# A change to a kernel

A Trainium2 kernel in Tile. Each change is traced through the code before it is run; then its result is given, and at the end why.

## The inputs

The reference program's inputs, by name, type and shape:

~~~text
x: float32 [128, 64, 128]
cond_1024: float32 [128, 128]
ctx_1024: float32 [128, 64, 128]
L0_xcond_adaln_w: float32 [128, 768]
L0_xcond_adaln_b: float32 [768]
L0_xcond_qkv_w: float32 [128, 384]
L0_xcond_qkv_b: float32 [384]
L0_xcond_sa_proj_w: float32 [128, 128]
L0_xcond_sa_proj_b: float32 [128]
L0_xcond_q_w: float32 [128, 128]
L0_xcond_q_b: float32 [128]
L0_xcond_kv_w: float32 [128, 256]
L0_xcond_kv_b: float32 [256]
L0_xcond_ca_proj_w: float32 [128, 128]
L0_xcond_ca_proj_b: float32 [128]
L0_xcond_fc1_w: float32 [128, 512]
L0_xcond_fc1_b: float32 [512]
L0_xcond_fc2_w: float32 [512, 128]
L0_xcond_fc2_b: float32 [128]
L1_xcond_Wq: float32 [128, 128]
L1_xcond_bq: float32 [128]
L1_xcond_Wkv: float32 [128, 256]
L1_xcond_bkv: float32 [256]
L1_xcond_Wp: float32 [128, 128]
L1_xcond_bp: float32 [128]
L1_xcond_Wss_q: float32 [128, 256]
L1_xcond_bss_q: float32 [256]
L1_xcond_Wss_kv: float32 [128, 256]
L1_xcond_bss_kv: float32 [256]
L2_xcond_W_mod: float32 [128, 768]
L2_xcond_b_mod: float32 [768]
L2_xcond_W_qkv: float32 [128, 384]
L2_xcond_b_qkv: float32 [384]
L2_xcond_W_proj: float32 [128, 128]
L2_xcond_b_proj: float32 [128]
L2_xcond_W_qc: float32 [128, 128]
L2_xcond_b_qc: float32 [128]
L2_xcond_W_kvc: float32 [128, 256]
L2_xcond_b_kvc: float32 [256]
L2_xcond_W_cproj: float32 [128, 128]
L2_xcond_b_cproj: float32 [128]
L2_xcond_W_mlp1: float32 [128, 512]
L2_xcond_b_mlp1: float32 [512]
L2_xcond_W_mlp2: float32 [512, 128]
L2_xcond_b_mlp2: float32 [128]
L3_xcond_ln_gamma: float32 [128]
L3_xcond_ln_beta: float32 [128]
L3_xcond_Wq: float32 [128, 128]
L3_xcond_Wk: float32 [128, 128]
L3_xcond_Wv: float32 [128, 128]
L3_xcond_router_W: float32 [384, 3]
L3_xcond_router_b: float32 [3]
L3_xcond_e_w1: float32 [3, 384, 256]
L3_xcond_e_b1: float32 [3, 256]
L3_xcond_e_w2: float32 [3, 256, 128]
L3_xcond_e_b2: float32 [3, 128]
L3_xcond_gate_w1: float32 [384, 128]
L3_xcond_gate_b1: float32 [128]
L3_xcond_gate_w2: float32 [128, 128]
L3_xcond_gate_b2: float32 [128]
L3_xcond_out_w: float32 [128, 128]
L3_xcond_out_b: float32 [128]
~~~

## The kernel

This version passes the check below. Parts that the changes do not touch are left out, as marked.

~~~python
from contextlib import ExitStack
import concourse.bass as bass
import concourse.tile as tile
from concourse import mybir
from concourse.bass import ts
from concourse.masks import make_identity
from concourse._compat import with_exitstack
F32 = mybir.dt.float32
AF = mybir.ActivationFunctionType
ALU = mybir.AluOpType
AX = mybir.AxisListType
PSUM = bass.MemoryType.PSUM
P = 128
NST = 16
TT = 4
NB = 8
L = 64
NT = TT * P
# ... lines 19 to 29 left out
_ROW = {}
for _name, _n in _VECS:
    _ROW[_name] = sum(n for _, n in _VECS[: len(_ROW)])
# ... lines 33 to 45 left out
_RAW = [
    "x", "cond_1024", "ctx_1024", *_WTS,
    "L0_xcond_ca_proj_b", "L1_xcond_bp", "L2_xcond_b_cproj", "L3_xcond_router_b", "L3_xcond_e_b2",
]
@with_exitstack
def tile_kernel(ctx: ExitStack, tc: tile.TileContext, a: dict, out: bass.AP):
    nc = tc.nc
    V, S, G, T = nc.vector, nc.scalar, nc.gpsimd, nc.tensor
    cp = ctx.enter_context(tc.tile_pool(name="cp", bufs=1))
    def const(shape, name):
        return cp.tile(shape, F32, tag=name, name=name)
# ... lines 57 to 59 left out
    cond = const([P, P], "cond")
    nc.sync.dma_start(cond, a["cond_1024"])
    vec_rows = const([_NVEC, P], "vec_rows")
    nc.scalar.dma_start(vec_rows, a["vecs"])
    mask = const([P, 4], "mask")
    nc.scalar.dma_start(mask, a["mask"])
    w = {}
    def load_weights(prefix, pool=cp):
        for name, (k, n) in _WTS.items():
            if name.startswith(prefix):
                t = pool.tile([P, k, n], F32, tag=name, name=name)
                src = a[name]
                if len(src.shape) == 3:
                    src = src.rearrange("e c n -> (e c) n")
                nc.sync.dma_start(t, src.rearrange("(k p) n -> p k n", p=P))
                w[name] = t
    xs = [const([P, TT, P], f"x{s}") for s in range(NST)]
    def load_groups(which):
        for s in which:
            nc.sync.dma_start(xs[s], x_d[s])
    load_weights("L0_xcond_adaln")
    load_groups((0, 1))
    load_weights(("L0_xcond_qkv", "L0_xcond_sa"))
    load_groups((2, 3))
    load_weights(("L0_xcond_q_", "L0_xcond_kv", "L0_xcond_ca", "L0_xcond_f"))
    load_groups(range(4, NST))
    load_weights("L1")
    load_weights("L2")
    load_weights(("L3_xcond_W", "L3_xcond_r", "L3_xcond_g", "L3_xcond_o"))
    row_bias = {}
    for name, n in (("L0_xcond_ca_proj_b", P), ("L1_xcond_bp", P), ("L2_xcond_b_cproj", P), ("L3_xcond_router_b", 3)):
        t = const([P, n], name)
        nc.scalar.dma_start(t, a[name].rearrange("(o n) -> o n", o=1).broadcast_to([P, n]))
        row_bias[name] = t
    e_b2 = const([3, P], "e_b2")
    nc.scalar.dma_start(e_b2, a["L3_xcond_e_b2"])
    ident = const([P, P], "ident")
# ... lines 97 to 112 stand in the diff
    scT = const([P, P], "scT")
    mods = {}
    def col(name, i=0):
# ... lines 116 to 181 stand in the diff
        return t.rearrange("p (b l) -> p b l", b=NB)
    ctx_rs = {eps: const([P, NST, TT], f"ctx_rs{i}") for i, eps in enumerate((1e-5, 1e-6))}
    ctx_nb = {eps: const([P, NST, TT], f"ctx_nb{i}") for i, eps in enumerate((1e-5, 1e-6))}
    def stats(pool, src, mv):
        st = pool.tile([P, TT, 6], F32, tag="st", name="st")
        for t in range(TT):
            V.bn_stats(st[:, t, :], src[:, t, :])
# ... lines 189 to 193 left out
    def power(rs, mv, eps):
        G.tensor_scalar(rs, mv[:, :, 1], eps, 1.0, ALU.add, ALU.mult)
        G.tensor_tensor(rs, rs, nhalf, ALU.pow)
        return rs
    def stats_of(pool, src, eps):
        mv = pool.tile([P, TT, 2], F32, tag="mv", name="mv")
        stats(pool, src, mv)
        return mv, inv_std(pool, mv, eps)
    def transposed(psum, src):
        ps = psum.tile([P, 512], F32, tag="mm", name="psT")
        for t in range(TT):
            T.transpose(ps[:, ts(t, P)], src[:, t, :], ident)
        return ps
    def modulated(pool, ps, name, scale, shift, s, tag="xm"):
        xm = pool.tile([P, NT], F32, tag=tag, name=tag)
        V.tensor_tensor(by_batch(xm), by_batch(ps), mod(name, scale, s), ALU.mult)
        G.tensor_tensor(by_batch(xm), by_batch(xm), mod(name, shift, s), ALU.add)
        return xm
    def modulated_by_act(pool, ps, name, scale, shift, s, tag="xm"):
        xm = pool.tile([P, NT], F32, tag=tag, name=tag)
        for b in range(NB):
            k = NB * s + b
            S.activation(
                xm[:, ts(b, L)], ps[:, ts(b, L)], AF.Identity,
                bias=mods[name][:, shift, k : k + 1], scale=mods[name][:, scale, k : k + 1],
            )
        return xm
    def normed_by_pool(pool, src, mv, rs, tag):
        nmu = pool.tile([P, TT], F32, tag="nmu" + tag, name="nmu")
        G.tensor_scalar(nmu, mv[:, :, 0], -1.0, 0.0, ALU.mult, ALU.add)
        xn = pool.tile([P, TT, P], F32, tag=tag, name=tag)
        for t in range(TT):
            G.tensor_scalar(
                xn[:, t, :], src[:, t, :], nmu[:, t : t + 1], rs[:, t : t + 1], ALU.add, ALU.mult
            )
        return xn
    def copied(pool, ps, tag):
        t = pool.tile([P, NT], F32, tag=tag, name=tag)
        S.copy(t, ps)
        return t
    turn = [0]
    def prepare(pools, at):
        pool, psum = pools[:2]
        s, layer = at["s"], at["layer"]
        eps = 1e-5 if layer == "L1c" else 1e-6
        cross = layer[2] == "c"
        if cross:
            c = pool.tile([P, TT, P], F32, tag="c", name="c", bufs=3)
            nc.sync.dma_start(c, ctx_d[s])
        yield
        mv, rs = stats_of(pool, xs[s], eps)
        yield
        xn = normed_by_pool(pool, xs[s], mv, rs, "xn")
# ... lines 247 to 253 stand in the diff
                        bias=ctx_nb[eps][:, s, t : t + 1], scale=ctx_rs[eps][:, s, t : t + 1],
                    )
        yield
        if layer == "L1c":
            kv_in = modulated_by_act(pool, transposed(psum, cn), "L1_xcond_Wss_kv", 0, 1, s, "cm")
        elif cross:
            kv_in = copied(pool, transposed(psum, cn), "cm")
        else:
            q_in = kv_in = modulated_by_act(pool, transposed(psum, xn), at["wmod"], 1, 0, s)
# ... lines 263 to 265 left out
        elif layer == "L1c":
            q_in = modulated(pool, transposed(psum, xn), "L1_xcond_Wss_q", 0, 1, s)
        else:
            q_in = copied(pool, transposed(psum, xn), "xm")
        yield
        pk = psum.tile([P, 512], F32, tag="mm", name="pk")
        T.matmul(pk, at["wk"], kv_in, start=True, stop=True)
        kT = pool.tile([P, NT], F32, tag="kT", name="kT")
        S.activation(kT, pk, AF.Identity, bias=at["bk"])
        i = turn[0] % 2
        turn[0] += 1
        vbd = vbds[i]
        kbd = pool.tile([P, 4, NB, L], F32, tag="kbd", name="kbd")
        for j in range(4):
            G.tensor_scalar(
                kbd[:, j], by_batch(kT), mask[:, j : j + 1], 1.0, ALU.mult, ALU.mult
            )
        yield
        pq = psum.tile([P, 512], F32, tag="mm", name="pq")
        T.matmul(pq, at["wq"], q_in, start=True, stop=True)
        qT = pool.tile([P, NT], F32, tag="qT", name="qT")
# ... lines 287 to 289 left out
        pvv = psum.tile([P, NB, L], F32, tag="mm", name="pvv")
        for b in range(NB):
            for j in range(2):
                T.matmul(
                    pvv[ts(j, L), b, :], kv_in[:, ts(b, L)], wv_pair[:, j],
# ... lines 295 to 297 left out
        S.copy(vbd[0:L, :, :, 0:HD], pv4[0:L])
        S.copy(vbd[L:P, :, :, HD : 2 * HD], pv4[L:P])
        at.update(qT=qT, kbd=kbd, vbd=vbd)
    def scores(pools, at, u):
        pool, _, psc, _ = pools
        qT, kbd = at["qT"], at["kbd"]
        sc = psc.tile([P, 4, 512], F32, tag="sc", name="sc")
# ... lines 305 to 317 left out
        V.tensor_tensor(
            e, sc.rearrange("p g (m k) -> p (g m) k", k=L),
            mx.unsqueeze(2).broadcast_to([P, 32, L]), ALU.subtract,
        )
        return e
    def turned(pools, e, eT, gg):
        pp = pools[3].tile([P, 2, 512], F32, tag="pt", name="pp")
        e6 = e.rearrange("p (g t i j) k -> p g t i (j k)", g=4, t=2, i=2)
        for g2 in range(2):
            for i in range(2):
                for t2 in range(2):
                    for h in range(2):
                        T.transpose(
                            pp[:, h, ts(4 * g2 + 2 * i + t2, L)],
                            e6[ts(h, L), 2 * gg + g2, t2, i], ident[ts(h, L), ts(h, L)],
                        )
        S.activation(eT[:, gg], pp, AF.Exp, scale=HD ** -0.5)
    def weighted(pools, at, u, eT):
        pool, psum = pools[:2]
        po = psum.tile([P, 2, 256], F32, tag="mm", name="po")
        e7 = eT.rearrange("p a h (g i t q) -> p a h g i t q", g=2, i=2, t=2)
        for i in range(2):
            for t2 in range(2):
                for h in range(2):
                    for g in range(4):
                        T.matmul(
                            po[ts(g, 32), i, ts(2 * t2 + h, L)],
                            at["vbd"][:, 4 * u + 2 * t2 + h, 2 * g + i, :],
# ... lines 346 to 348 left out
        if u == 0:
            at["o"] = pool.tile([P, 2, NT], F32, tag="o", name="o")
        S.copy(at["o"][:, :, ts(u, 256)], po)
    def finish(pools, at):
        pool, psum = pools[:2]
        s, o = at["s"], at["o"]
        cross = at["layer"][2] == "c"
        sums = dp.tile([16, NT], F32, tag="sums", name="sums", bufs=2)
        for g in range(4):
            nc.sync.dma_start(
                sums[ts(g, 4), :].rearrange("(i j) t -> j i t", i=2),
                o[32 * g + 16 : 32 * g + 18, :, :],
            )
        rc = pool.tile([P, L], F32, tag="rc", name="rc")
        nc.sync.dma_start(rc, sums.rearrange("h (c t) -> (h c) t", t=L))
        for g in range(4):
            nc.sync.dma_start(o[32 * g + 16 : 32 * g + 32, 0, :], o[32 * g : 32 * g + 16, 1, :])
        yield
# ... lines 367 to 373 stand in the diff
            for i in range(2):
                t = pool.tile([P, TT, P], F32, tag=f"gt{i}", name="gt")
                for h in range(2):
                    r = gates[at["wp"]][i].rearrange("(s t h) c -> s h t c", t=TT, h=2)[s, h]
# ... lines 378 to 384 stand in the diff
        yield
        py = psum.tile([P, TT, P], F32, tag="mm", name="py")
        for t in range(TT):
            T.matmul(py[:, t, :], oT[:, ts(t, P)], w[at["wp"]][:, 0], start=True, stop=True)
        if cross:
            V.tensor_add(xs[s], xs[s], py)
        else:
            y = pool.tile([P, TT, P], F32, tag="y", name="y")
            V.tensor_tensor(y, py, gt[0], ALU.mult)
            G.tensor_tensor(xs[s], xs[s], y, ALU.add)
    def attend(pools, ats):
        n = len(ats)
        prep = [prepare(pools, at) for at in ats]
        fin = [finish(pools, at) for at in ats]
# ... lines 399 to 409 stand in the diff
            )
            if u == 0:
                go(prep, i + 4)
            if now:
                now["e"] = scores(pools, now["at"], now["u"])
            if last:
                last["eT"] = pools[0].tile([P, 2, 2, 512], F32, tag="eT", name="eT")
                turned(pools, last["e"], last["eT"], 0)
            if past:
                weighted(pools, past["at"], past["u"], past["eT"])
            if u == 0:
                go(fin, i - 3)
                go(prep, i + 1)
            else:
                go(prep, i + 1)
            if last:
                turned(pools, last["e"], last["eT"], 1)
            if u == 0:
                go(prep, i + 2)
                go(fin, i - 2)
                go(prep, i + 3)
            else:
                go(prep, i + 1)
                go(prep, i + 2)
# ... lines 434 to 439 stand in the diff
                "L0s": ("L0_xcond_adaln_w", "L0_xcond_qkv_w", "L0_xcond_qkv_b", "L0_xcond_sa_proj_w"),
                "L2s": ("L2_xcond_W_mod", "L2_xcond_W_qkv", "L2_xcond_b_qkv", "L2_xcond_W_proj"),
            }[layer]
            m = w[wqkv][:, 0]
            return dict(
                s=s, layer=layer, wmod=wmod, wp=wp, wq=m[:, 0:P], bq=col(bqkv, 0),
                wk=m[:, P : 2 * P], bk=col(bqkv, 1), wv=m[:, 2 * P : 3 * P],
            )
        wq, bq, wkv, bkv, wp = {
            "L0c": (
                "L0_xcond_q_w", "L0_xcond_q_b", "L0_xcond_kv_w", "L0_xcond_kv_b",
                "L0_xcond_ca_proj_w",
            ),
            "L1c": ("L1_xcond_Wq", "L1_xcond_bq", "L1_xcond_Wkv", "L1_xcond_bkv", "L1_xcond_Wp"),
            "L2c": (
                "L2_xcond_W_qc", "L2_xcond_b_qc", "L2_xcond_W_kvc", "L2_xcond_b_kvc",
                "L2_xcond_W_cproj",
            ),
        }[layer]
        m = w[wkv][:, 0]
        return dict(
# ... lines 461 to 475 stand in the diff
        stats(pool, c, mv)
        nmu = pool.tile([P, TT], F32, tag="nmuc", name="nmuc")
        G.tensor_scalar(nmu, mv[:, :, 0], -1.0, 0.0, ALU.mult, ALU.add)
# ... lines 479 to 499 stand in the diff
            V.scalar_tensor_tensor(
                by_batch(d["y"]), by_batch(d["py"]), col(b2), mod(wmod, 5, d["s"]),
                ALU.add, ALU.mult,
            )
        def leave(d):
            pt = psum.tile([P, 512], F32, tag="mm", name="psB")
            for t in range(TT):
                T.transpose(pt[:, ts(t, P)], d["y"][:, ts(t, P)], ident)
            V.tensor_add(xs[d["s"]], xs[d["s"]], pt.rearrange("p (t c) -> p t c", t=TT))
        ds = [dict(s=s) for s in range(NST)]
# ... lines 510 to 519 stand in the diff
            go(enter, j + 1)
            go(hidden, j, 1)
            go(output, j - 1, 1)
# ... lines 523 to 661 stand in the diff
        def sb(shape, tag, bufs=2):
            return pool.tile(shape, F32, tag=tag, name=tag, bufs=bufs)
        def load(d):
            s = d["s"]
            d["c"] = sb([P, TT, P], "c", 3)
            nc.sync.dma_start(d["c"], ctx_d[s])
            d["mv"], d["rs"] = stats_of(pool, xs[s], 1e-5)
        def norm(d):
            d["xn"] = normed_by_pool(pool, xs[d["s"]], d["mv"], d["rs"], "xn")
        def nx(d):
            ps = transposed(pmm, d["xn"])
            d["nx"] = sb([P, NT], "nx", 3)
            S.activation(
                d["nx"], ps, AF.Identity, bias=col("L3_xcond_ln_beta"),
                scale=col("L3_xcond_ln_gamma"),
            )
        def context(d):
            ps = transposed(pmm, d["c"])
            d["cT"] = sb([P, NT], "cT")
# ... lines 681 to 687 stand in the diff
            ps = mm("psc")[:, : TT * L].rearrange("p (t k) -> p t k", t=TT)
            for t in range(TT):
                for h in range(2):
                    r = ts(2 * t + h, L)
                    T.matmul(ps[ts(h, L), t, :], d["qT"][:, r], d["cT"][:, r], start=True, stop=True)
            mx = sb([P, TT], "mx")
            V.tensor_reduce(mx, ps, AX.X, ALU.max)
            e = d["e"] = sb([P, TT, L], "e")
            V.tensor_tensor(e, ps, mx.unsqueeze(2).broadcast_to([P, TT, L]), ALU.subtract)
        def weights(d):
            e = d["e"]
            S.activation(e, e, AF.Exp, scale=P ** -0.5)
# ... lines 700 to 706 stand in the diff
                    pd[r, :, r], e[r], sm[r].unsqueeze(2).broadcast_to([L, TT, L]), ALU.mult
                )
        def turn_weights(d):
            ps = transposed(pmm, d["pd"])
            d["pT"] = sb([P, NT], "pT")
            S.copy(d["pT"], ps)
        def evidence(d):
            ps = mm("pu")
            for t in range(TT):
                T.matmul(
                    ps[:, ts(t, P)], d["c"][:, t, :], d["pT"][:, ts(t, P)], start=True, stop=True
                )
            d["u"] = sb([P, NT], "u", 3)
            S.copy(d["u"], ps)
        def router(d):
            ps = mm("pr")
# ... lines 723 to 735 stand in the diff
            T.transpose(ps[:, 0:P], d["lgT"].rearrange("p h l -> p (h l)"), ident)
            lv = ps[:, 0:P].rearrange("p (t e) -> p t e", t=TT)[:, :, 0:3]
            lm = sb([P, TT], "lm")
            V.tensor_reduce(lm, lv, AX.X, ALU.max)
            d["lg"] = sb([P, TT, 3], "lg")
            V.tensor_tensor(d["lg"], lv, lm.unsqueeze(2).broadcast_to([P, TT, 3]), ALU.subtract)
        def shares(d):
            lg = d["lg"]
            S.activation(lg, lg, AF.Exp)
# ... lines 745 to 751 stand in the diff
        def turn_shares(d):
            ps = mm("pp")
            T.transpose(ps[:, 0:P], d["pr"].rearrange("p t e -> p (t e)"), ident)
            d["prT"] = sb([P, P], "prT")
            S.copy(d["prT"], ps[:, 0:P])
# ... lines 757 to 772 stand in the diff
        def gate(d):
            ps = mm("pg")
            for t in range(TT):
                T.matmul(
                    ps[:, ts(t, P)], d[6][:, ts(t, P)], w["L3_xcond_gate_w2"][:, 0],
                    start=True, stop=True,
                )
# ... lines 780 to 786 stand in the diff
            d["acc"] = sb([P, TT, P], "acc")
        def output(d, t):
            po = po_pool.tile([P, 4, P], F32, tag="po", name="po")
            for ex in range(3):
# ... lines 791 to 799 stand in the diff
                V.scalar_tensor_tensor(
                    acc, po[:, ex, :], d["pr"][:, t, ex : ex + 1], acc, ALU.mult, ALU.add
                )
            V.tensor_add(acc, po[:, 3, :], acc)
        def store(d):
            acc = d["acc"]
            G.tensor_tensor(acc, acc, d["g"], ALU.mult)
            G.tensor_tensor(acc, acc, xs[d["s"]], ALU.add)
            nc.sync.dma_start(out_d[d["s"]], acc)
        ds = [dict(s=s) for s in range(NST)]
        def go(f, j, *more):
            if 0 <= j < NST:
                f(ds[j], *more)
        go(load, 0)
        go(norm, 0)
        go(load, 1)
        for j in range(-2, NST):
            a_, b_, c_ = j, j + 1, j + 2
            go(norm, c_ + 1)
# ... lines 819 to 821 left out
            go(nx, c_)
# ... lines 823 to 843 left out
    with ExitStack() as stack:
        pool = stack.enter_context(tc.tile_pool(name="wk", bufs=2))
        pmm = stack.enter_context(tc.tile_pool(name="mm", bufs=3, space=PSUM))
        ph_pool = stack.enter_context(tc.tile_pool(name="ph", bufs=3, space=PSUM))
        po_pool = stack.enter_context(tc.tile_pool(name="po", bufs=2, space=PSUM))
        with tc.manual_schedule():
            layer_3(pool, pmm, ph_pool, po_pool)
def kernel(**inputs):
# ... lines 852 to 866 left out
    shape = given["x"].shape
# ... lines 868 to 872 left out
~~~

## The check

Each version is built for the chip and then run in the instruction-level simulator with its race detector on. The run must end, and the outputs must be finite and agree with the reference within bounds. A version can fail by a data race, a semaphore race, a deadlock, NaN or inf, wrong values, a read of memory that it has not written, or a refusal by the build. The simulator fills memory that was never written with NaN and refuses most reads of bytes that still belong to an earlier tile. Tile gives a tile its slot at its first write; tiles of one tag take their slots in the order in which the code first writes them, while other ready work may be reordered; a deadlock over slots is found when the kernel is built.

## Change 1, to the kernel above

~~~diff
--- before.py
+++ after.py
@@ -97,16 +97,22 @@
     make_identity(nc, ident)
     nhalf = const([P, TT], "nhalf")
     G.memset(nhalf, -0.5)
-    masked = ExitStack()
-    mp = masked.enter_context(tc.tile_pool(name="mp", bufs=1))
+    stack = ExitStack()
+    mp = stack.enter_context(tc.tile_pool(name="mp", bufs=1))
     dp = ctx.enter_context(tc.tile_pool(name="dp", bufs=1, space=bass.MemoryType.DRAM))
-    vbds = []
-    for i in range(2):
-        t = mp.tile([P, NB, 8, 32], F32, tag=f"vbd{i}", name=f"vbd{i}")
+    pools = (
+        stack.enter_context(tc.tile_pool(name="wk", bufs=2)),
+        stack.enter_context(tc.tile_pool(name="mm", bufs=2, space=PSUM)),
+        stack.enter_context(tc.tile_pool(name="sc", bufs=1, space=PSUM)),
+        stack.enter_context(tc.tile_pool(name="pt", bufs=1, space=PSUM)),
+    )
+    def mm(name):
+        return pools[1].tile([P, 512], F32, tag="mm", name=name)
+    vbds = [mp.tile([P, NB, 8, 32], F32, tag=f"vbd{i}", name=f"vbd{i}") for i in range(2)]
+    def clear(t):
         G.memset(t, 0.0)
         G.memset(t[0:L, :, :, 16:17], 1.0)
         G.memset(t[L:P, :, :, 17:18], 1.0)
-        vbds.append(t)
     vec = const([P, _NVEC], "vec")
     vec1 = const([P, _NVEC], "vec1")
     condT = const([P, P], "condT")
@@ -116,66 +122,65 @@
         r = _ROW[name] + i
         return vec[:, r : r + 1]
     proj_bias = {}
-    def modulations(ps0, *which):
-        for wname, bname, n, scales in which:
-            m = const([P, n, P], "mod_" + wname)
-            for i in range(n):
-                pm = ps0.tile([P, 512], F32, tag="ps", name="pm")
-                T.matmul(pm[:, :P], w[wname][:, 0, ts(i, P)], scT, start=True, stop=True)
+    def modulations(wname, bname, n, scales):
+        mods[wname] = const([P, n, P], "mod_" + wname)
+        def part(which):
+            pm = mm("pm")
+            for j, i in enumerate(which):
+                T.matmul(pm[:, ts(j, P)], w[wname][:, 0, ts(i, P)], scT, start=True, stop=True)
+            for j, i in enumerate(which):
                 r = _ROW[bname] + i
                 b = (vec1 if i in scales else vec)[:, r : r + 1]
-                V.tensor_scalar_add(m[:, i, :], pm[:, :P], b)
-            mods[wname] = m
-    def folded_column(ps0, wp, bp, bv, i):
-        pb = ps0.tile([P, 512], F32, tag="ps", name="pb")
+                V.tensor_scalar_add(mods[wname][:, i, :], pm[:, ts(j, P)], b)
+        return [lambda q=q: part(range(q, min(q + 2, n))) for q in range(0, n, 2)]
+    def folded_column(wp, bp, bv, i):
+        pb = mm("pb")
         T.matmul(pb[:, 0:1], w[wp][:, 0], col(bv, i), start=True, stop=True)
         t = const([P, 1], "pb_" + wp)
         V.tensor_add(t, pb[:, 0:1], col(bp))
         proj_bias[wp] = t
     gates = {}
-    def gate_table(ps0, wmod, wp):
+    def gate_table(wmod, wp):
         table = dp.tile([2, P, P], F32, tag="gate_" + wp, name="gate_" + wp)
         rows = const([P, 2, P], "gate_rows")
         gb = const([P, P], "gate_bias")
         V.tensor_scalar_mul(gb, mods[wmod][:, 2, :], proj_bias[wp])
+        pg = mm("pg")
         for i, src in enumerate((mods[wmod][:, 2, :], gb)):
-            pg = ps0.tile([P, 512], F32, tag="ps", name="pg")
-            T.transpose(pg[:, :P], src, ident)
-            V.tensor_copy(rows[:, i, :], pg[:, :P])
+            T.transpose(pg[:, ts(i, P)], src, ident)
+        V.tensor_copy(rows, pg[:, 0 : 2 * P].rearrange("p (i c) -> p i c", i=2))
         nc.sync.dma_start(table.rearrange("i b c -> b i c"), rows)
         gates[wp] = table
-    def folded_row(ps0, wp, bp, bv):
+    def folded_row(wp, bp, bv):
         bvs = const([P, P], "bvs")
         V.tensor_copy(bvs, col(bv, 1).broadcast_to([P, P]))
-        pb = ps0.tile([P, 512], F32, tag="ps", name="pb")
+        pb = mm("pb")
         T.matmul(pb[:, :P], bvs, w[wp][:, 0], start=True, stop=True)
         V.tensor_add(row_bias[bp], row_bias[bp], pb[:, :P])
         proj_bias[wp] = row_bias[bp]
-    with tc.tile_pool(name="ps0", bufs=2, space=PSUM) as ps0:
-        pc = ps0.tile([P, 512], F32, tag="ps", name="pc")
+    def condition():
+        pc = mm("pc")
         T.transpose(pc[:, :P], cond, ident)
         V.tensor_copy(condT, pc[:, :P])
         S.activation(scT, pc[:, :P], AF.Silu)
-        pv = ps0.tile([P, 512], F32, tag="ps", name="pv")
+        pv = mm("pv")
         T.transpose(pv[:, :_NVEC], vec_rows, ident[:_NVEC, :_NVEC])
         V.tensor_copy(vec, pv[:, :_NVEC])
         V.tensor_scalar_add(vec1, vec, 1.0)
-        modulations(ps0, ("L0_xcond_adaln_w", "L0_xcond_adaln_b", 6, (1, 4)))
-        folded_column(ps0, "L0_xcond_sa_proj_w", "L0_xcond_sa_proj_b", "L0_xcond_qkv_b", 2)
-        gate_table(ps0, "L0_xcond_adaln_w", "L0_xcond_sa_proj_w")
-        folded_row(ps0, "L0_xcond_ca_proj_w", "L0_xcond_ca_proj_b", "L0_xcond_kv_b")
-    def later_layers():
-        with tc.tile_pool(name="ps0", bufs=4, space=PSUM) as ps0:
-            modulations(
-                ps0,
-                ("L1_xcond_Wss_q", "L1_xcond_bss_q", 2, (0,)),
-                ("L1_xcond_Wss_kv", "L1_xcond_bss_kv", 2, (0,)),
-                ("L2_xcond_W_mod", "L2_xcond_b_mod", 6, (1, 4)),
-            )
-            folded_column(ps0, "L2_xcond_W_proj", "L2_xcond_b_proj", "L2_xcond_b_qkv", 2)
-            gate_table(ps0, "L2_xcond_W_mod", "L2_xcond_W_proj")
-            folded_row(ps0, "L1_xcond_Wp", "L1_xcond_bp", "L1_xcond_bkv")
-            folded_row(ps0, "L2_xcond_W_cproj", "L2_xcond_b_cproj", "L2_xcond_b_kvc")
+    first_mods = modulations("L0_xcond_adaln_w", "L0_xcond_adaln_b", 6, (1, 4))
+    def first_tables():
+        folded_column("L0_xcond_sa_proj_w", "L0_xcond_sa_proj_b", "L0_xcond_qkv_b", 2)
+        gate_table("L0_xcond_adaln_w", "L0_xcond_sa_proj_w")
+        folded_row("L0_xcond_ca_proj_w", "L0_xcond_ca_proj_b", "L0_xcond_kv_b")
+    later_tables = [
+        *modulations("L1_xcond_Wss_kv", "L1_xcond_bss_kv", 2, (0,)),
+        *modulations("L1_xcond_Wss_q", "L1_xcond_bss_q", 2, (0,)),
+        *modulations("L2_xcond_W_mod", "L2_xcond_b_mod", 6, (1, 4)),
+        lambda: folded_row("L1_xcond_Wp", "L1_xcond_bp", "L1_xcond_bkv"),
+        lambda: folded_column("L2_xcond_W_proj", "L2_xcond_b_proj", "L2_xcond_b_qkv", 2),
+        lambda: gate_table("L2_xcond_W_mod", "L2_xcond_W_proj"),
+        lambda: folded_row("L2_xcond_W_cproj", "L2_xcond_b_cproj", "L2_xcond_b_kvc"),
+    ]
     def mod(name, i, s):
         return mods[name][:, i, ts(s, NB)].unsqueeze(2).broadcast_to([P, NB, L])
     def by_batch(t):
@@ -247,7 +252,7 @@
         if cross:
             cn = c
             if layer != "L0c":
-                cn = pool.tile([P, TT, P], F32, tag="cn", name="cn")
+                cn = pool.tile([P, TT, P], F32, tag="cn", name="cn", bufs=1)
                 for t in range(TT):
                     S.activation(
                         cn[:, t, :], c[:, t, :], AF.Identity,
@@ -367,7 +372,7 @@
         V.reciprocal(rc, rc)
         recs = dp.tile([16, NT], F32, tag="recs", name="recs", bufs=2)
         nc.sync.dma_start(recs.rearrange("h (c t) -> (h c) t", t=L), rc)
-        rb = pool.tile([P, NT], F32, tag="rb", name="rb")
+        rb = pool.tile([P, NT], F32, tag="rb", name="rb", bufs=1)
         nc.sync.dma_start(rb, recs.unsqueeze(1).broadcast_to([16, HD, NT]))
         if not cross:
             gt = []
@@ -378,7 +383,7 @@
                     nc.sync.dma_start(t[ts(h, L)], r.unsqueeze(0).broadcast_to([L, TT, P]))
                 gt.append(t)
         yield
-        oT = pool.tile([P, NT], F32, tag="oT", name="oT")
+        oT = pool.tile([P, NT], F32, tag="oT", name="oT", bufs=1)
         G.tensor_tensor(oT, o[:, 0, :], rb, ALU.mult)
         bias = proj_bias[at["wp"]].unsqueeze(1).broadcast_to([P, TT, P]) if cross else gt[1]
         G.tensor_tensor(xs[s], xs[s], bias, ALU.add)
@@ -399,11 +404,16 @@
         def go(gens, i):
             if 0 <= i < n:
                 next(gens[i], None)
-        for i, parts in enumerate((8, 5, 3, 2)):
-            for _ in range(parts):
+        def ahead(*which):
+            for i in which:
                 go(prep, i)
+        heads = [
+            lambda: ahead(0, 1, 2, 0, 1, 0, 1),
+            lambda: ahead(0, 0, 0, 0, 0),
+            lambda: ahead(2, 1, 1, 2, 3, 3),
+        ]
         halves = [dict(at=at, u=u) for at in ats for u in range(2)]
-        for k in range(2 * n + 6):
+        def step(k):
             i, u = divmod(k, 2)
             now, last, past = (
                 halves[k - d] if 0 <= k - d < 2 * n else None for d in range(3)
@@ -434,6 +444,7 @@
                 go(fin, i - 1)
                 go(fin, i - 2)
                 go(prep, i + 4)
+        return heads, [lambda k=k: step(k) for k in range(2 * n + 5)]
     def attention_of(s, layer):
         if layer[2] == "s":
             wmod, wqkv, bqkv, wp = {
@@ -461,15 +472,8 @@
             s=s, layer=layer, wp=wp, wq=w[wq][:, 0], bq=col(bq), wk=m[:, 0:P], bk=col(bkv, 0),
             wv=m[:, P : 2 * P],
         )
-    def mlp(wmod, w1, b1, w2, b2, beside=None):
-        with ExitStack() as stack:
-            pool = stack.enter_context(tc.tile_pool(name="wk", bufs=2))
-            psum = stack.enter_context(tc.tile_pool(name="mm", bufs=3, space=PSUM))
-            ph_pool = stack.enter_context(tc.tile_pool(name="ph", bufs=3, space=PSUM))
-            py_pool = stack.enter_context(tc.tile_pool(name="py", bufs=2, space=PSUM))
-            with tc.manual_schedule():
-                mlp_loop(pool, psum, ph_pool, py_pool, wmod, w1, b1, w2, b2, beside)
-    def measure_context(pool, s):
+    def measure_context(s):
+        pool = pools[0]
         c = pool.tile([P, TT, P], F32, tag="c", name="c", bufs=3)
         nc.sync.dma_start(c, ctx_d[s])
         mv = pool.tile([P, TT, 2], F32, tag="mvc", name="mvc")
@@ -479,21 +483,26 @@
         for eps in ctx_rs:
             rs = power(ctx_rs[eps][:, s], mv, eps)
             G.tensor_tensor(ctx_nb[eps][:, s], nmu, rs, ALU.mult)
-    def mlp_loop(pool, psum, ph_pool, py_pool, wmod, w1, b1, w2, b2, beside):
+    def mlp(wmod, w1, b1, w2, b2, beside):
+        pool, psum, psc, ppt = pools
         def measure(d):
             d["mv"], d["rs"] = stats_of(pool, xs[d["s"]], 1e-6)
         def norm(d):
             d["xn"] = normed_by_pool(pool, xs[d["s"]], d["mv"], d["rs"], "xn")
         def enter(d):
             d["xm"] = modulated(pool, transposed(psum, d["xn"]), wmod, 4, 3, d["s"])
-            d["h"] = pool.tile([P, 4, NT], F32, tag="h", name="h")
+            d["h"] = pool.tile([P, 4, NT], F32, tag="e", name="h")
         def hidden(d, f):
-            ph = ph_pool.tile([P, 512], F32, tag="ph", name="ph")
+            if f == 0:
+                d["ph"] = psc.tile([P, 4, 512], F32, tag="sc", name="ph")
+            ph = d["ph"][:, f]
             T.matmul(ph, w[w1][:, 0, ts(f, P)], d["xm"], start=True, stop=True)
             S.activation(d["h"][:, f, :], ph, AF.Gelu_apprx_tanh, bias=col(b1, f))
         def output(d, f):
             if f == 0:
-                d["py"] = py_pool.tile([P, 512], F32, tag="py", name="py")
+                if not pys:
+                    pys.append(ppt.tile([P, 2, 512], F32, tag="pt", name="py"))
+                d["py"] = pys[0][:, d["s"] % 2]
             T.matmul(d["py"], w[w2][:, f, :], d["h"][:, f, :], start=f == 0, stop=f == 3)
         def gate(d):
             d["y"] = pool.tile([P, NT], F32, tag="y", name="y")
@@ -510,10 +519,12 @@
         def go(f, j, *more):
             if 0 <= j < NST:
                 f(ds[j], *more)
-        go(measure, 0)
-        go(norm, 0)
-        go(measure, 1)
-        for j in range(-1, NST + 2):
+        pys = []
+        def head():
+            go(measure, 0)
+            go(norm, 0)
+            go(measure, 1)
+        def turn(j):
             go(norm, j + 2)
             go(hidden, j, 0)
             go(output, j - 1, 0)
@@ -523,139 +534,205 @@
             go(measure, j + 3)
             go(hidden, j, 2)
             go(output, j - 1, 2)
-            if beside and 0 <= j < NST:
-                beside(pool, j)
+            if 0 <= j < NST:
+                beside(j)
             go(hidden, j, 3)
             go(output, j - 1, 3)
             go(leave, j - 2)
             go(gate, j - 1)
-    def attention_pools(stack):
-        pool = stack.enter_context(tc.tile_pool(name="wk", bufs=2))
-        psum = stack.enter_context(tc.tile_pool(name="mm", bufs=2, space=PSUM))
-        psc = stack.enter_context(tc.tile_pool(name="sc", bufs=1, space=PSUM))
-        ppt = stack.enter_context(tc.tile_pool(name="pt", bufs=1, space=PSUM))
-        return pool, psum, psc, ppt
-    groups = range(NST)
-    with ExitStack() as stack:
-        pools = attention_pools(stack)
-        with tc.manual_schedule():
-            attend(pools, [attention_of(s, layer) for layer in ("L0s", "L0c") for s in groups])
-    later_layers()
-    mlp(
-        "L0_xcond_adaln_w", "L0_xcond_fc1_w", "L0_xcond_fc1_b", "L0_xcond_fc2_w", "L0_xcond_fc2_b",
-        measure_context,
-    )
-    with ExitStack() as stack:
-        pools = attention_pools(stack)
-        with tc.manual_schedule():
-            attend(
-                pools, [attention_of(s, layer) for layer in ("L1c", "L2s", "L2c") for s in groups]
-            )
-    masked.close()
-    keep = ctx.enter_context(tc.tile_pool(name="keep", bufs=1))
-    load_weights("L3_xcond_e", keep)
-    def kept(shape, name):
-        return keep.tile(shape, F32, tag=name, name=name)
-    g_b2 = kept([P, P], "g_b2")
-    r = _ROW["L3_xcond_gate_b2"]
-    nc.scalar.dma_start(g_b2, a["vecs"][r : r + 1, :].broadcast_to([P, P]))
-    out_b = kept([1, P], "out_b")
-    r = _ROW["L3_xcond_out_b"]
-    nc.scalar.dma_start(out_b, a["vecs"][r : r + 1, :])
-    r_b = kept([P, 1], "r_b")
-    V.memset(r_b, 0.0)
-    for t in range(TT):
-        nc.scalar.dma_start(
-            r_b[32 * t : 32 * t + 3, :], a["L3_xcond_router_b"].rearrange("(n o) -> n o", o=1)
-        )
-    three = kept([1, TT, 32], "three")
-    V.memset(three, 0.0)
-    V.memset(three[:, :, 0:3], 1.0)
-    b2p = kept([P, TT, 32], "b2p")
-    V.memset(b2p, 0.0)
-    rw = kept([P, 3, 32], "rw")
-    V.memset(rw, 0.0)
-    V.tensor_copy(rw[:, 0, 0:3], w["L3_xcond_router_W"][:, 0, :])
-    V.tensor_copy(rw[:, 2, 0:3], w["L3_xcond_router_W"][:, 2, :])
-    w_qk = kept([P, P], "w_qk")
-    w_ev = kept([P, 3, 256], "w_ev")
-    w_gev = kept([P, P], "w_gev")
-    w_2o = kept([P, 6, P], "w_2o")
-    b_2o = kept([P, TT, P], "b_2o")
-    V.memset(b_2o, 0.0)
-    ab = kept([P, 7, P], "ab")
-    ra = kept([P, NST, 2], "ra")
-    pds, prs = [], []
-    for i in range(2):
-        t = kept([P, TT, P], f"pd{i}")
-        G.memset(t, 0.0)
-        pds.append(t)
-        t = kept([P, TT, 32], f"pr{i}")
-        G.memset(t, 0.0)
-        prs.append(t)
-    with tc.tile_pool(name="ps3", bufs=2, space=PSUM) as ps3, tc.tile_pool(
-        name="tmp", bufs=2
-    ) as tmp:
-        def ps():
-            return ps3.tile([P, 512], F32, tag="ps", name="ps")
-        def turned_weight(src, tag):
-            p = ps()
-            T.transpose(p[:, :P], src, ident)
-            t = tmp.tile([P, P], F32, tag=tag, name=tag)
-            V.tensor_copy(t, p[:, :P])
-            return t
-        wqT = turned_weight(w["L3_xcond_Wq"][:, 0], "wqT")
-        wkT = turned_weight(w["L3_xcond_Wk"][:, 0], "wkT")
-        p = ps()
-        T.matmul(p[:, :P], wqT, wkT, start=True, stop=True)
-        V.tensor_copy(w_qk, p[:, :P])
-        wvT = turned_weight(w["L3_xcond_Wv"][:, 0], "wvT")
+        return head, [lambda j=j: turn(j) for j in range(-1, NST + 2)]
+    def kept(shape, name, tag=None):
+        return cp.tile(shape, F32, tag=tag or name, name=name)
+    k3 = {}
+    def l3_loads():
+        pool = pools[0]
+        e_w1 = a["L3_xcond_e_w1"].rearrange("e (k p) n -> p e k n", p=P)
+        k3["w_1"] = kept([P, 3, 256], "w_1", "L0_xcond_adaln_w")
+        k3["raw1"] = pool.tile([P, 6, 256], F32, tag="kbd", name="raw1")
         for ex in range(3):
-            p = ps()
-            T.matmul(p[:, :256], wvT, w["L3_xcond_e_w1"][:, 3 * ex + 1, :], start=True, stop=True)
-            V.tensor_copy(w_ev[:, ex, :], p[:, :256])
-        p = ps()
-        T.matmul(p[:, :P], wvT, w["L3_xcond_gate_w1"][:, 1, :], start=True, stop=True)
-        V.tensor_copy(w_gev, p[:, :P])
-        p = ps()
-        T.matmul(p[:, :3], wvT, w["L3_xcond_router_W"][:, 1, :], start=True, stop=True)
-        V.tensor_copy(rw[:, 1, 0:3], p[:, :3])
-        for q in range(6):
-            w2T = turned_weight(w["L3_xcond_e_w2"][:, q, :], "w2T")
-            p = ps()
-            T.matmul(p[:, :P], w2T, w["L3_xcond_out_w"][:, 0], start=True, stop=True)
-            V.tensor_copy(w_2o[:, q, :], p[:, :P])
-        p = ps()
-        T.transpose(p[:, :3], e_b2, ident[0:3, 0:3])
-        V.tensor_copy(b2p[:, :, 0:3], p[:, 0:3].unsqueeze(1).broadcast_to([P, TT, 3]))
-        p = ps()
+            nc.sync.dma_start(k3["raw1"][:, 2 * ex : 2 * ex + 2], e_w1[:, ex, 1:3])
+        k3["raw2"] = pool.tile([P, 6, P], F32, tag="eT", name="raw2")
+        nc.sync.dma_start(
+            k3["raw2"], a["L3_xcond_e_w2"].rearrange("e (k p) n -> p (e k) n", p=P)
+        )
+        for ex in range(3):
+            nc.sync.dma_start(k3["w_1"][:, ex], e_w1[:, ex, 0])
+        r = _ROW["L3_xcond_gate_b2"]
+        k3["g_b2"] = kept([P, P], "g_b2")
+        nc.sync.dma_start(k3["g_b2"], a["vecs"][r : r + 1, :].broadcast_to([P, P]))
+        r = _ROW["L3_xcond_out_b"]
+        k3["out_b"] = kept([1, P], "out_b")
+        nc.sync.dma_start(k3["out_b"], a["vecs"][r : r + 1, :])
+        k3["r_b"] = kept([P, 1], "r_b")
+        G.memset(k3["r_b"], 0.0)
+        for t in range(TT):
+            nc.sync.dma_start(
+                k3["r_b"][32 * t : 32 * t + 3, :],
+                a["L3_xcond_router_b"].rearrange("(n o) -> n o", o=1),
+            )
+        k3["three"] = kept([1, TT, 32], "three")
+        G.memset(k3["three"], 0.0)
+        G.memset(k3["three"][:, :, 0:3], 1.0)
+        k3["b2p"] = kept([P, TT, 32], "b2p")
+        G.memset(k3["b2p"], 0.0)
+        k3["rw"] = kept([P, 3, 32], "rw")
+        G.memset(k3["rw"], 0.0)
+        k3["b_2o"] = kept([P, TT, P], "b_2o", "L0_xcond_fc1_w")
+        G.memset(k3["b_2o"], 0.0)
+        for i in range(2):
+            k3[f"pd{i}"] = kept([P, TT, P], f"pd{i}", ("L0_xcond_fc2_w", "L0_xcond_qkv_w")[i])
+            G.memset(k3[f"pd{i}"], 0.0)
+            k3[f"pr{i}"] = kept([P, TT, 32], f"pr{i}")
+            G.memset(k3[f"pr{i}"], 0.0)
+        k3["w_qk"] = kept([P, P], "w_qk")
+        k3["w_gev"] = kept([P, P], "w_gev")
+        k3["w_ev"] = kept([P, 3, 256], "w_ev", "L2_xcond_W_mod")
+        k3["w_2o"] = kept([P, 6, P], "w_2o", "mod_L0_xcond_adaln_w")
+        k3["ab"] = kept([P, 7, P], "ab")
+        k3["ra"] = kept([P, NST, 2], "ra")
+    def l3_turned():
+        p = mm("ps")
+        for i, n in enumerate("qkv"):
+            T.transpose(p[:, ts(i, P)], w["L3_xcond_W" + n][:, 0], ident)
+        T.transpose(p[:, 3 * P : 3 * P + 3], e_b2, ident[0:3, 0:3])
+        k3["wT"] = pools[0].tile([P, 3, P], F32, tag="oT", name="wT", bufs=1)
+        V.tensor_copy(k3["wT"], p[:, 0 : 3 * P].rearrange("p (i c) -> p i c", i=3))
+        V.tensor_copy(
+            k3["b2p"][:, :, 0:3], p[:, 3 * P : 3 * P + 3].unsqueeze(1).broadcast_to([P, TT, 3])
+        )
+    def l3_small():
+        p, wT, rw = mm("ps"), k3["wT"], k3["rw"]
+        T.matmul(p[:, 0:P], wT[:, 0], wT[:, 1], start=True, stop=True)
         T.matmul(
-            p[:, :P], b2p.rearrange("p t e -> p (t e)"), w["L3_xcond_out_w"][:, 0],
+            p[:, P : 2 * P], wT[:, 2], w["L3_xcond_gate_w1"][:, 1, :], start=True, stop=True
+        )
+        T.matmul(
+            p[:, 2 * P : 2 * P + 3], wT[:, 2], w["L3_xcond_router_W"][:, 1, :],
+            start=True, stop=True,
+        )
+        V.tensor_copy(k3["w_qk"], p[:, 0:P])
+        V.tensor_copy(k3["w_gev"], p[:, P : 2 * P])
+        V.tensor_copy(rw[:, 1, 0:3], p[:, 2 * P : 2 * P + 3])
+        V.tensor_copy(rw[:, 0, 0:3], w["L3_xcond_router_W"][:, 0, :])
+        V.tensor_copy(rw[:, 2, 0:3], w["L3_xcond_router_W"][:, 2, :])
+    def l3_evidence(exs):
+        p = mm("ps")
+        for i, ex in enumerate(exs):
+            T.matmul(
+                p[:, ts(i, 256)], k3["wT"][:, 2], k3["raw1"][:, 2 * ex, :], start=True, stop=True
+            )
+        for i, ex in enumerate(exs):
+            V.tensor_copy(k3["w_ev"][:, ex, :], p[:, ts(i, 256)])
+    def l3_second(qs, part):
+        p, n = mm("ps"), len(qs)
+        if part == 0:
+            for i, q in enumerate(qs):
+                T.transpose(p[:, ts(i, P)], k3["raw2"][:, q, :], ident)
+            k3["w2T"] = pools[0].tile([P, 4, P], F32, tag="o", name="w2T")
+            dst = k3["w2T"][:, 0:n]
+        else:
+            for i, q in enumerate(qs):
+                T.matmul(
+                    p[:, ts(i, P)], k3["w2T"][:, i], w["L3_xcond_out_w"][:, 0],
+                    start=True, stop=True,
+                )
+            dst = k3["w_2o"][:, qs[0] : qs[0] + n]
+        V.tensor_copy(dst, p[:, 0 : n * P].rearrange("p (i c) -> p i c", i=n))
+    def l3_bias():
+        p = mm("ps")
+        T.matmul(
+            p[:, :P], k3["b2p"].rearrange("p t e -> p (t e)"), w["L3_xcond_out_w"][:, 0],
             start=True, stop=False,
         )
-        T.matmul(p[:, :P], three.rearrange("p t e -> p (t e)"), out_b, start=False, stop=True)
+        T.matmul(
+            p[:, :P], k3["three"].rearrange("p t e -> p (t e)"), k3["out_b"],
+            start=False, stop=True,
+        )
         for t in range(TT):
-            V.tensor_copy(b_2o[ts(t, 32), t, :], p[ts(t, 32), :P])
-        for q in range(7):
-            p = ps()
+            V.tensor_copy(k3["b_2o"][ts(t, 32), t, :], p[ts(t, 32), :P])
+    def l3_anchor(qs):
+        p = mm("ps")
+        for i, q in enumerate(qs):
             if q < 6:
-                lhs = w["L3_xcond_e_w1"][:, 3 * (q // 2) + 2, ts(q % 2, P)]
-                b = col("L3_xcond_e_b1", q)
+                lhs = k3["raw1"][:, 2 * (q // 2) + 1, ts(q % 2, P)]
             else:
-                lhs, b = w["L3_xcond_gate_w1"][:, 2, :], col("L3_xcond_gate_b1")
-            T.matmul(p[:, :P], lhs, condT, start=True, stop=True)
-            V.tensor_scalar_add(ab[:, q, :], p[:, :P], b)
-        p = ps()
+                lhs = w["L3_xcond_gate_w1"][:, 2, :]
+            T.matmul(p[:, ts(i, P)], lhs, condT, start=True, stop=True)
+        for i, q in enumerate(qs):
+            b = col("L3_xcond_e_b1", q) if q < 6 else col("L3_xcond_gate_b1")
+            V.tensor_scalar_add(k3["ab"][:, q, :], p[:, ts(i, P)], b)
+    def l3_router():
+        p = mm("ps")
         for t in range(TT):
             T.matmul(
-                p[ts(t, 32), 0:32], rw[:, 2, :],
+                p[ts(t, 32), 0:32], k3["rw"][:, 2, :],
                 condT.rearrange("c (s b) -> c s b", b=NB)[:, :, 2 * t : 2 * t + 2],
                 start=True, stop=True,
             )
-        V.tensor_scalar_add(ra.rearrange("p s b -> p (s b)"), p[:, 0:32], r_b)
-    mlp(
-        "L2_xcond_W_mod", "L2_xcond_W_mlp1", "L2_xcond_b_mlp1", "L2_xcond_W_mlp2", "L2_xcond_b_mlp2",
-    )
+        V.tensor_scalar_add(k3["ra"].rearrange("p s b -> p (s b)"), p[:, 0:32], k3["r_b"])
+    l3_parts = [
+        l3_loads, l3_turned, l3_small, lambda: l3_evidence((0, 1)), lambda: l3_evidence((2,)),
+        lambda: l3_second((0, 1, 2, 3), 0), lambda: l3_second((0, 1, 2, 3), 1),
+        lambda: l3_second((4, 5), 0), lambda: l3_second((4, 5), 1), l3_bias,
+        lambda: l3_anchor((0, 1)), lambda: l3_anchor((2, 3)), lambda: l3_anchor((4, 5)),
+        lambda: l3_anchor((6,)), l3_router,
+    ]
+    groups = range(NST)
+    def stages():
+        first, steps_1 = attend(
+            pools, [attention_of(s, layer) for layer in ("L0s", "L0c") for s in groups]
+        )
+        second, steps_2 = attend(
+            pools, [attention_of(s, layer) for layer in ("L1c", "L2s", "L2c") for s in groups]
+        )
+        def beside_0(j):
+            measure_context(j)
+            if j < len(later_tables):
+                later_tables[j]()
+        def beside_2(j):
+            if j < len(l3_parts):
+                l3_parts[j]()
+        head_0, turns_0 = mlp(
+            "L0_xcond_adaln_w", "L0_xcond_fc1_w", "L0_xcond_fc1_b", "L0_xcond_fc2_w",
+            "L0_xcond_fc2_b", beside_0,
+        )
+        head_2, turns_2 = mlp(
+            "L2_xcond_W_mod", "L2_xcond_W_mlp1", "L2_xcond_b_mlp1", "L2_xcond_W_mlp2",
+            "L2_xcond_b_mlp2", beside_2,
+        )
+        last = 5
+        def side_by_side(xs_, ys_):
+            for i in range(max(len(xs_), len(ys_))):
+                for z in (xs_, ys_):
+                    if i < len(z):
+                        z[i]()
+        condition()
+        clear(vbds[0])
+        first[0]()
+        clear(vbds[1])
+        first_mods[0]()
+        first[1]()
+        first[2]()
+        steps_1[0]()
+        first_mods[1]()
+        first_mods[2]()
+        first_tables()
+        for f in steps_1[1:-last]:
+            f()
+        head_0()
+        side_by_side(steps_1[-last:], turns_0[:last])
+        for f in turns_0[last:-2]:
+            f()
+        side_by_side(second, turns_0[-2:])
+        for f in steps_2[:-last]:
+            f()
+        head_2()
+        side_by_side(steps_2[-last:], turns_2[:last])
+        for f in turns_2[last:]:
+            f()
+    with tc.manual_schedule():
+        stages()
+    stack.close()
     def layer_3(pool, pmm, ph_pool, po_pool):
         def mm(name):
             return pmm.tile([P, 512], F32, tag="mm", name=name)
@@ -681,7 +758,7 @@
             S.copy(d["cT"], ps)
         def queries(d):
             ps = mm("pq")
-            T.matmul(ps, w_qk, d["nx"], start=True, stop=True)
+            T.matmul(ps, k3["w_qk"], d["nx"], start=True, stop=True)
             d["qT"] = sb([P, NT], "qT")
             S.copy(d["qT"], ps)
         def score(d):
@@ -700,7 +777,7 @@
             sm = sb([P, TT], "sm")
             V.tensor_reduce(sm, e, AX.X, ALU.add)
             V.reciprocal(sm, sm)
-            pd = d["pd"] = pds[d["s"] % 2]
+            pd = d["pd"] = k3["pd%d" % (d["s"] % 2)]
             for h in range(2):
                 r = ts(h, L)
                 G.tensor_tensor(
@@ -723,13 +800,13 @@
             for i, src in enumerate((d["nx"], d["u"])):
                 for t in range(TT):
                     T.matmul(
-                        ps[ts(t, 32), 0:P], rw[:, i, :], src[:, ts(t, P)],
+                        ps[ts(t, 32), 0:P], k3["rw"][:, i, :], src[:, ts(t, P)],
                         start=i == 0, stop=i == 1,
                     )
             d["lgT"] = sb([P, 2, L], "lgT")
             V.tensor_tensor(
                 d["lgT"], ps[:, 0:P].rearrange("p (h l) -> p h l", h=2),
-                ra[:, d["s"], :].unsqueeze(2).broadcast_to([P, 2, L]), ALU.add,
+                k3["ra"][:, d["s"], :].unsqueeze(2).broadcast_to([P, 2, L]), ALU.add,
             )
         def logits(d):
             ps = mm("pl")
@@ -745,7 +822,7 @@
             lm = sb([P, TT], "ls")
             V.tensor_reduce(lm, lg, AX.X, ALU.add)
             V.reciprocal(lm, lm)
-            pr = d["pr"] = prs[d["s"] % 2]
+            pr = d["pr"] = k3["pr%d" % (d["s"] % 2)]
             V.tensor_tensor(
                 pr[:, :, 0:3], lg, lm.unsqueeze(2).broadcast_to([P, TT, 3]), ALU.mult
             )
@@ -757,16 +834,16 @@
         def hidden(d, q):
             ps = ph_pool.tile([P, 512], F32, tag="ph", name="ph")
             if q < 6:
-                wn = w["L3_xcond_e_w1"][:, 3 * (q // 2), ts(q % 2, P)]
-                we = w_ev[:, q // 2, ts(q % 2, P)]
+                wn = k3["w_1"][:, q // 2, ts(q % 2, P)]
+                we = k3["w_ev"][:, q // 2, ts(q % 2, P)]
             else:
-                wn, we = w["L3_xcond_gate_w1"][:, 0, :], w_gev
+                wn, we = w["L3_xcond_gate_w1"][:, 0, :], k3["w_gev"]
             T.matmul(ps, wn, d["nx"], start=True, stop=False)
             T.matmul(ps, we, d["u"], start=False, stop=True)
             h = sb([P, NT], f"h{q}")
             V.tensor_tensor(
                 by_batch(h), by_batch(ps),
-                ab[:, q, ts(d["s"], NB)].unsqueeze(2).broadcast_to([P, NB, L]), ALU.add,
+                k3["ab"][:, q, ts(d["s"], NB)].unsqueeze(2).broadcast_to([P, NB, L]), ALU.add,
             )
             S.activation(h, h, AF.Silu)
             d[q] = h
@@ -780,7 +857,7 @@
             g = d["g"] = sb([P, TT, P], "g")
             V.tensor_tensor(
                 g, ps.rearrange("p (t c) -> p t c", t=TT),
-                g_b2.unsqueeze(1).broadcast_to([P, TT, P]), ALU.add,
+                k3["g_b2"].unsqueeze(1).broadcast_to([P, TT, P]), ALU.add,
             )
             S.activation(g, g, AF.Tanh, scale=0.5)
             G.tensor_scalar(g, g, 0.5, 0.5, ALU.mult, ALU.add)
@@ -791,9 +868,9 @@
                 for r in range(2):
                     q = 2 * ex + r
                     T.matmul(
-                        po[:, ex, :], d[q][:, ts(t, P)], w_2o[:, q, :], start=r == 0, stop=r == 1
+                        po[:, ex, :], d[q][:, ts(t, P)], k3["w_2o"][:, q, :], start=r == 0, stop=r == 1
                     )
-            T.matmul(po[:, 3, :], d["prT"], b_2o[:, t, :], start=True, stop=True)
+            T.matmul(po[:, 3, :], d["prT"], k3["b_2o"][:, t, :], start=True, stop=True)
             acc = d["acc"][:, t, :]
             S.activation(acc, po[:, 0, :], AF.Identity, scale=d["pr"][:, t, 0:1])
             for ex in (1, 2):
~~~

### Trace

1. The hunks in order.
   - Hunk 1: pools `wk`, `mm` (2), `sc` (1), `pt` (1) open once beside `mp`; `mm(name)` draws from `mm`; `clear` splits off the memsets of `vbds`.
   - Hunk 2: `modulations`, `folded_column`, `gate_table` and `folded_row` use tag `mm` and are cut into parts, with two 128-column slices to a bank.
   - Hunks 3-5: `cn`, `rb` and `oT` become `bufs=1`.
   - Hunks 6-7: `attend` returns three heads and `2 * n + 5` steps.
   - Hunks 8-10: `mlp` draws on the shared pools: `h` under tag `e`, `ph` under `sc`, and one `py` tile under `pt`.
   - Hunk 11: the layer 3 set-up becomes `l3_parts`, with `raw1` under `kbd`, `raw2` under `eT`, `wT` under `oT`, `w2T` under `o`, and several kept tiles under old weight tags. `stages` interleaves it all.
   - Last hunks: `layer_3` reads `k3[...]`.

2. PSUM space. `mm` takes 2 banks, `sc` `[P, 4, 512]` takes 4 and `pt` `[P, 2, 512]` takes 2, which is 8. The Trainium skill's PSUM page gives 8 banks of 2 KiB per partition. `stack.close()` precedes the layer 3 pools of 3 + 3 + 2, so 8 again.

3. Does `range(2 * n + 5)` drop work? The old last trip was k = 2n+5, so i = n+2, u = 1. It called `go(fin, n+1)`, `go(fin, n)` and preps past n, all rejected by `0 <= i < n`. Nothing is lost. The heads give prep 0 eight turns, prep 1 five, prep 2 three and prep 3 two, as `(8, 5, 3, 2)` did.

4. Are the modulations written before use? `first[0]` takes prep 0 and prep 1 through three segments, ending at `xn`. The first `modulated_by_act` is the fourth segment, in `first[1]`, after `first_mods[0]` has written slices 0 and 1. `first_tables()` runs before `steps_1[1:]`, and the first read of `gates` is in `finish`. That order holds.

5. Shapes of reused weight tags. `w_1` is 768 floats per partition on `L0_xcond_adaln_w`, whose six 128-column slices are 768. `w_2o` `[P, 6, P]` takes the tag of `mods["L0_xcond_adaln_w"]`, the same size. `pd1` has 512 floats on the qkv tag with 384, and a tag takes its largest tile. The old tiles' last readers are in layer 0, traced before `l3_loads`.

6. Does `py` collide with attention's `pp` on the single `pt` slot? The last `turned` is at k = 2n, index 0 of `steps_1[-5:]`. `py` is first written by `output(0, 0)` at turn j = 1, index 2. At the other end, `gate(15)` reads it at j = 16, between the heads of the second `attend`, and the next `turned` belongs to `steps_2[1]`. The order is sound. `ph` on `sc` follows likewise, since the last `scores` is at k = 2n-1.

7. `cn` with one buffer. In steady state, item i+2 is transposed at u = 0 before item i+3 writes `cn`. In `second[0]` the order is 0, 1, 2, 0, 1, 0, 1, so `cn` of item 1 is written by ScalarE in code before item 0's transposes in `second[1]`. Can TensorE reach those transposes without ScalarE? Ahead of them stand `output(15, f)`, whose `h` was finished in turn 15, and `leave(14)`, whose PSUM is read by VectorE. Neither waits on the second `cn`. No cycle shows there if the engines advance separately.

8. `rb` and `oT` with one buffer inside attention. For item m, `finish` runs segment 1 at k = 2m+3, segment 2 (`rb`) at 2m+4, segment 3 (reads `rb`, writes `oT`) at 2m+5, and segment 4 (matmuls read `oT`) at 2m+6. Item m+1 writes `oT` at 2m+7. Each tile's readers precede the next write.

9. Now `wT`, on the same `oT` slot: `k3["wT"] = pools[0].tile([P, 3, P], F32, tag="oT", name="wT", bufs=1)`. Is attention finished when it is written? Tabulate `side_by_side(steps_2[-last:], turns_2[:last])`, n = 48, step before turn:
   - index 0: k = 96, then j = -1.
   - index 1: k = 97 (segment 1 of item 47), then j = 0 with `l3_loads`.
   - index 2: k = 98 (segment 2 of item 47), then j = 1 with `l3_turned`, which writes `wT`.
   - index 3: k = 99, i = 49, u = 1: `go(fin, i - 2)` is segment 3 of item 47, which writes `oT`; then j = 2 with `l3_small`, which reads `wT`.
   - index 4: k = 100: `go(fin, i - 3)` is segment 4 of item 47; then j = 3 with `l3_evidence((0, 1))`, which reads `wT`.
   - Afterwards j = 4 brings `l3_evidence((2,))`, the last reader of `wT`.

   So `wT` takes the slot after item 46's `oT` (written at k = 97, read at k = 98), and item 47's `oT` is next in line while three groups of `wT` readers are still ahead in the code.

10. Can `wT` be released before item 47's `oT` is needed? Its release needs the matmuls of `l3_evidence`, reading `k3["wT"][:, 2]`. Those write `p = mm("ps")`, a tile of tag `mm`. Earlier in the code, segment 4 of item 47 first-writes its own tile of that tag, `py = psum.tile([P, TT, P], F32, tag="mm", name="py")`, with `T.matmul(py[:, t, :], oT[:, ts(t, P)], ...)`. Tiles of one tag are first written in code order, so the evidence tiles cannot overtake this `py`. The `py` matmul needs `oT`, whose first write `G.tensor_tensor(oT, o[:, 0, :], rb, ALU.mult)` needs the slot held by `wT`.

11. The cycle is closed: `oT` of item 47 waits for the release of `wT`; `wT` waits for the evidence matmuls; those wait, by the order of tag `mm` and by TensorE's place in the code, for `py`; and `py` waits for `oT`. Does reordering break it? Moving other ready work cannot pass the `mm` order, and `wT` is written before this `oT` by the tag order itself. Two buffers would have been needed at that point, and both calls state `bufs=1`.

12. Other borrowed tags. `raw1` on `kbd` and `raw2` on `eT` are loaded at index 1. All preps are done by then, and the last `eT` was started at index 0 with two slots. `w2T` on `o` comes at j = 5, after item 47's segment 4. `h` on `e` follows the last `scores`. These raise nothing. `later_tables` in the first overlap uses no `oT`.

13. Weighing. The `cn` order in `second[0]` is at most possible trouble, and a total of SBUF bytes cannot be formed with the left-out lines. The `oT`/`wT` cycle follows from printed lines on every schedule that keeps the stated tag order. The build is expected to find a slot deadlock before any value is computed.

Verdict before the run: it deadlocks (chance of passing: 4 in 100).

### Result

The version deadlocked.

~~~text
DeadlockException: Deadlock detected!
Tile oT_24325 (needed by I-24326, InstTensorTensor from kernel.py::387) is waiting for a slot of tag 'oT' (without tag= or offset=, a tile's tag is its name) of pool 'wk' (bufs=1); all of that tag's slots are held by wT_24317.
If the tiles on a line above must be live at the same time, raise bufs= for their tag or give some of them another tag.
  line 946, in kernel: with _tile.TileContext(nc) as tc:
~~~

## Trying a fix

Steps 9 to 11 found it: oT_24325 is item 47's `oT`, needed by I-24326; wT_24317 holds the sole slot. `wT` must leave that queue; tag `cn` (bufs=1) is finished by then and large enough.

~~~diff
--- before.py
+++ after.py
@@ -596,5 +596,5 @@
             T.transpose(p[:, ts(i, P)], w["L3_xcond_W" + n][:, 0], ident)
         T.transpose(p[:, 3 * P : 3 * P + 3], e_b2, ident[0:3, 0:3])
-        k3["wT"] = pools[0].tile([P, 3, P], F32, tag="oT", name="wT", bufs=1)
+        k3["wT"] = pools[0].tile([P, 3, P], F32, tag="cn", name="wT", bufs=1)
         V.tensor_copy(k3["wT"], p[:, 0 : 3 * P].rearrange("p (i c) -> p i c", i=3))
         V.tensor_copy(
~~~

The last `cn` is transposed in a prep that ends before `steps_2[-last:]`, and no `cn` follows `wT`, so nothing earlier in the code waits for its release. `wT` has 384 floats against 512 for `cn`, so no space is added. Item 47's `oT` then follows item 46's directly. What remains is a hidden second fault: an SBUF total that left-out lines decide, or a later deadlock or race among the borrowed tags, which printed orders do not suggest. Chance of passing: 80 in 100.

The patched version passed the check.

The run confirms that with `wT` off tag `oT` the build completes and the check passes; it was not run on a chip. The patch cures the fault for the check and gives up no overlap or buffer: `wT` only shares the slot of a finished `cn`. Calling `l3_turned` and its dependent parts after segment 4 of item 47 would be another place to mend.

## Why change 1 failed

The rule, from the code and the stated tag order: a single-slot tag must not pass to a tile whose readers come after the next user of that slot and wait, directly or through another tag, on what that user writes. Before the change the set-up of layer 3 drew from its own pools `ps3` and `tmp`, after the attention pools had closed, so no tile of it stood in attention's queue.

On a chip. The build stops while the instructions are being ordered, so no program exists and nothing reaches a chip.

The trace in hindsight. Steps 9 to 11 decided it: the table of k against j, then the chain back through `py`. The message confirms the holder and the waiter; the path between them is read from the code.

Step 7's open doubt over `cn` is settled for the build: the patched version keeps `bufs=1` and the same head order. Apart from `wT`, the borrowed tags of step 12 stay as they were, and they passed the check. The byte total that step 13 left unformed rests on left-out lines; the patched version fits.

To carry over. When a change lends a one-buffer tag to a new tile inside two interleaved stages, list that tag's first writes in code order across the seam, and check that every reader of each tile can run without waiting for the next writer or for anything that depends on it, including through other shared tags such as `mm`.
